# A change to a kernel

A Trainium2 kernel in raw Bass. Each change is traced through the code before it is run; then its result is given, and at the end why.

## The inputs

The reference program's inputs, by name, type and shape:

~~~text
x: float32 [6250, 64]
src: int32 [206250]
dst: int32 [206250]
edge_attr_16: float32 [206250, 16]
edge_attr_32: float32 [206250, 32]
L0_gnn_W1: float32 [80, 64]
L0_gnn_b1: float32 [64]
L0_gnn_Wres: float32 [64, 64]
L0_gnn_bres: float32 [64]
L1_gnn_Wq0: float32 [64, 64]
L1_gnn_bq0: float32 [64]
L1_gnn_Wk0: float32 [64, 64]
L1_gnn_bk0: float32 [64]
L1_gnn_Wv0: float32 [64, 64]
L1_gnn_bv0: float32 [64]
L1_gnn_We0: float32 [32, 64]
L1_gnn_Ws0: float32 [64, 64]
L1_gnn_bs0: float32 [64]
L1_gnn_Wq1: float32 [64, 64]
L1_gnn_bq1: float32 [64]
L1_gnn_Wk1: float32 [64, 64]
L1_gnn_bk1: float32 [64]
L1_gnn_Wv1: float32 [64, 64]
L1_gnn_bv1: float32 [64]
L1_gnn_We1: float32 [32, 64]
L1_gnn_Ws1: float32 [64, 64]
L1_gnn_bs1: float32 [64]
L1_gnn_Wq2: float32 [64, 64]
L1_gnn_bq2: float32 [64]
L1_gnn_Wk2: float32 [64, 64]
L1_gnn_bk2: float32 [64]
L1_gnn_Wv2: float32 [64, 64]
L1_gnn_bv2: float32 [64]
L1_gnn_We2: float32 [32, 64]
L1_gnn_Ws2: float32 [64, 64]
L1_gnn_bs2: float32 [64]
L1_gnn_prelu_a: float32 []
~~~

## The kernel

This version passes the check below. Parts that the changes do not touch are left out, as marked.

~~~python
import numpy as np
from contextlib import ExitStack
import concourse.bass as bass
from concourse import mybir
F32 = mybir.dt.float32
I32 = mybir.dt.int32
I16 = mybir.dt.int16
BF16 = mybir.dt.bfloat16
ALU = mybir.AluOpType
ACT = mybir.ActivationFunctionType
AX = mybir.AxisListType
BIG = 2.0 ** 99
EPS = 1e-5
T = 8
BE = 128 * T
BIAS = 6
W = 42
SL = 4
class Sizes:
    def __init__(self, n, e):
        self.n = n
        self.e = e
        self.blocks = -(-e // BE)
        self.blocks += self.blocks % 2
        self.tiles = -(-(n + 1 + W) // 256) * 2
        self.nc = self.tiles * 128
        self.idle = n + 1
        self.peel = (self.blocks - 4) % 3 + 1
        self.smax = W + self.blocks + -(-(n + 1) // W) + 3 + 3
        assert self.idle + W <= self.nc and self.smax <= 512
class At:
    def __init__(self, i, c):
        self.i, self.c = i, c
    def __add__(self, d):
        return At(self.i, self.c + d)
    def __sub__(self, d):
        return At(self.i, self.c - d)
    @property
    def slot(self):
        return self.c % 3
    def times(self, k, add):
        return self.i * k + (self.c // 3 * k + add)
    def value(self):
        return self.i * 3 + self.c
def gnn_program(nc, z, a):
    ctx = ExitStack()
    with ctx:
        build(nc, z, a, ctx)
def build(nc, z, a, ctx):
    B, NCOL, NT, SM = z.blocks, z.nc, z.tiles, z.smax
    N = z.n
    def sb(name, shape, dt=F32):
        return ctx.enter_context(nc.sbuf_tensor(name, shape, dt))
    def pb(name, shape, dt=F32):
        return ctx.enter_context(nc.psum_tensor(name, shape, dt))
    def sem(name):
        return ctx.enter_context(nc.semaphore(name))
    XR = sb("XR", [128, NT, 64])
    WK = sb("WK", [128, NT, 64])
    hT = sb("hT", [65, NCOL])
    acc = sb("acc", [66, NCOL])
    SQ = sb("SQ", [128, NT, 64])
# ... lines 63 to 96 left out
    G = [Gall[:, 128 * T * u:128 * T * u + 128 * T].rearrange("p (j c) -> p j c", c=128) for u in range(3)]
# ... lines 98 to 103 left out
    O = [sb(f"O{u}", [128, T, W]) for u in range(3)]
    Ob = [sb(f"Ob{u}", [128, T, W], BF16) for u in range(3)]
    db = [sb(f"db{u}", [128, T * 128], I16) for u in range(3)]
    OTs = [sb(f"OTs{u}", [128, T, 128], BF16) for u in range(3)]
    kj = sb("kj", [128, T, 64])
    vj = [sb(f"vj{u}", [128, T, 64]) for u in range(3)]
    vals = [sb(f"vals{u}", [128, T, 66]) for u in range(3)]
    al = [sb(f"al{u}", [128, 2 * T]) for u in range(3)]
    tb = [sb(f"tb{u}", [16, 128]) for u in range(3)]
    flg = [sb(f"flg{u}", [16, 128]) for u in range(3)]
    Fs = sb("Fs", [16, 128])
# ... lines 115 to 121 left out
    X = sb("X", [W, 2, T + 1])
# ... lines 123 to 125 left out
    df = sb("df", [W, 2])
    fb = [sb(f"fb{u}", [W, 66]) for u in range(3)]
    dd = sb("dd", [128, T, 2])
    pE = [pb(f"pE{u}", [128, T * 64]) for u in range(3)]
    pY = pb("pY", [128, 512])
    pQ = pb("pQ", [128, 512])
# ... lines 132 to 139 left out
    def dram(name, shape, dt=F32):
        return nc.dram_tensor(name, shape, dt, kind="Internal").ap()
    PT = dram("PT", [NCOL, 192], BF16)
    D16 = dram("D16", [B, BE], I16)
    KV = [dram(f"KV{l}", [NCOL, 128]) for l in range(3)]
    QT = [dram(f"QT{l}", [NCOL, 192], BF16) for l in range(3)]
    def place(names):
        return {n: k + 1 for k, n in enumerate(names)}
    def row(v, m):
        return v.rearrange("(a m) -> a m", a=1) if m else v
# ... lines 150 to 156 left out
    NWL = 4 + T + 3 * (6 + 4 + 2) + 1
    W_ALL = 16 * NWL
    HB = B // 2
# ... lines 160 to 167 left out
    def sync_setup(e):
# ... lines 169 to 184 left out
        e.dma_start(D16.rearrange("b m -> (b m)").rearrange("(p c) -> p c", p=128), dnarrow).then_inc(s_dn, 16)
        e.dma_start(pra[:, :], a["prelu"].rearrange("(a m) -> a m", a=1).to_broadcast([128, 1])).then_inc(s_w, 16)
    def scalar_setup(e):
        e.dma_start(fl[:, 0, :], a["dst_first"]).then_inc(s_fl, 16)
        e.dma_start(fl[:, 1, :], a["dst_last"]).then_inc(s_fl, 16)
# ... lines 190 to 208 left out
    def vector_setup(e):
# ... lines 210 to 220 left out
        e.wait_ge(su_V, pSV["spanf"])
        e.tensor_scalar(wi[:, 1, :], wf[:, 0, :], 1.0 / W, None, ALU.mult).then_inc(su_V, 1)
        e.wait_ge(su_V, pSV["guess"])
        e.tensor_copy(wf[:, 1, :], wi[:, 1, :]).then_inc(su_V, 1)
        e.wait_ge(su_V, pSV["guessf"])
        e.scalar_tensor_tensor(wf[:, 0, :], wf[:, 1, :], -float(W), wf[:, 0, :], ALU.mult, ALU.add).then_inc(su_V, 1)
        e.wait_ge(su_V, pSV["rest"])
        e.tensor_scalar(wf[:, 2, :], wf[:, 0, :], 0.0, None, ALU.is_lt).then_inc(su_V, 1)
# ... lines 229 to 240 left out
        e.tensor_tensor_scan(pe_[:, 1, 1:B + 1], pe_[:, 3, 0:B], pe_[:, 0, 0:B], 0.0,
                             ALU.mult, ALU.add).then_inc(su_V, 1)
        e.wait_ge(su_V, pSV["scan"])
        e.scalar_tensor_tensor(pe_[:, 2, 0:B], pe_[:, 1, 0:B], -float(W), flf[:, 0, :],
                               ALU.mult, ALU.add).then_inc(su_V, 1)
        e.wait_ge(su_V, pSV["delta"])
        e.tensor_tensor(pe_[:, 0, 0:B - 1], pe_[:, 2, 1:B], pe_[:, 2, 0:B - 1], ALU.subtract).then_inc(su_V, 1)
# ... lines 248 to 253 left out
        for k in range(2):
            e.tensor_scalar(cmp_[0:HB, k, :], iof[0:HB, :], pcol[0:HB, 0, k:k + 1], None,
                            ALU.is_ge).then_inc(su_V, 1)
            e.tensor_scalar(dlh[0:HB, k, :], ones[0:HB, :], pcol[0:HB, 1, k:k + 1], None,
                            ALU.mult).then_inc(su_V, 1)
        e.wait_ge(su_P, pSP["g1"])
        e.wait_ge(su_V, pSV["f0"])
        e.scalar_tensor_tensor(bf[:, :], iof[:, :], float(W), pG[:, 0:SM], ALU.mult, ALU.add).then_inc(su_V, 1)
        e.wait_ge(su_V, pSV["base"])
        e.tensor_scalar(bf[:, :], bf[:, :], f0[:, 0:1], idle, ALU.add, ALU.min).then_inc(su_V, 1)
        e.tensor_scalar(cmp_[:, 0, :], pS[:, 0:SM], float(B), idle, ALU.is_ge, ALU.mult).then_inc(su_V, 1)
        e.wait_ge(su_V, pSV["over"])
        e.tensor_tensor(bf[:, :], bf[:, :], cmp_[:, 0, :], ALU.max).then_inc(su_V, 1)
        e.wait_ge(su_V, pSV["base2"])
        e.tensor_copy(tbl[:, :, 1], bf[:, :]).then_inc(su_V, 1)
        e.tensor_scalar(tbl[:, :, 0], pS[:, 0:SM], float(B - 1), None, ALU.min).then_inc(su_V, 1)
        e.tensor_scalar(n3[:, 0, :], iof[0:1, :], 3.0, 4.0 + z.peel, ALU.mult, ALU.add).then_inc(su_V, 1)
        e.wait_ge(su_V, pSV["n0"])
        e.tensor_scalar(n3[:, 0, :], n3[:, 0, :], pe_[:, 1, B:B + 1], None, ALU.is_le).then_inc(su_V, 1)
# ... lines 273 to 285 left out
        e.wait_ge(su_V, pSV["rowf"])
        e.tensor_scalar(pmf[:, 1:2], pmf[:, 0:1], float(W), -float(W), ALU.is_ge, ALU.mult).then_inc(su_V, 1)
        e.tensor_scalar(pmf[:, 2:3], pmf[:, 0:1], 2.0 * W, -float(W), ALU.is_ge, ALU.mult).then_inc(su_V, 1)
        e.wait_ge(su_V, pSV["row2"])
        e.tensor_tensor(pmf[:, 3:4], pmf[:, 1:2], pmf[:, 2:3], ALU.add).then_inc(su_V, 1)
        e.wait_ge(su_V, pSV["row12"])
        e.tensor_tensor(pmf[:, 0:1], pmf[:, 0:1], pmf[:, 3:4], ALU.add).then_inc(su_V, 1)
        e.tensor_scalar(cmp_[:, 1, 0:W + 1], iof[:, 0:W + 1], 3.0, None, ALU.mult).then_inc(su_V, 1)
        e.wait_ge(su_V, pSV["thirds"])
        e.tensor_scalar(cmp_[:, 1, 0:W + 1], cmp_[:, 1, 0:W + 1], pmf[:, 4:5], None, ALU.is_le).then_inc(su_V, 1)
# ... lines 296 to 303 left out
        for u in range(3):
            e.memset(flg[u][:, :], 0.0).then_inc(su_V, 1)
            e.memset(vals[u][:, :, 64:66], 1.0).then_inc(su_V, 1)
    def tensor_setup(e):
        e.wait_ge(su_V, pSV["step0"])
# ... lines 309 to 322 left out
    NG = -(-NT // 4)
    tiles_of = [min(4, NT - 4 * c) for c in range(NG)]
    PART = 4
# ... lines 326 to 329 left out
    def node_phase(name, kind, w, H, kv, qt):
# ... lines 331 to 338 left out
        for c in range(NG if tables else 0):
            before_qt[c] = qt_landed[c % SL]
            qt_landed[c % SL] += 16
            if kv is not None:
                before_kv[c] = kv_landed[c % SL]
                kv_landed[c % SL] += 16
# ... lines 345 to 351 left out
        else:
            rounds = [(range(*p), (), ()) for p in parts]
        late = range(NG) if kv is not None else ()
        fold_V = ["den", "rcp", "avg", "val"] + {"mid": ["neg", "act"]}.get(kind, ["xr"])
        end_V = fold_V[-1]
        norm_V = ["sum", "mean", "cen", "sq", "ssq", "var", "rstd", "nrm"]
        col_bank = (pE[2], pY)
        kv_bank = (pE[0], pE[1])
        q_bank = (pQ, pE[0] if kv is None else pE[2])
        q_P, q_A, q_V = ["qs"], ["qf", "sk", "hi"], ["rr", "mi", "lo"]
        oV, oP, oA, oG = [], [], [], []
        for n, (fo, co, ta) in enumerate(rounds):
# ... lines 364 to 368 left out
            if norm:
# ... lines 370 to 372 left out
                if fo:
                    oV += [(o, n) for o in norm_V]
                    oA += [("std", n)]
            if tables and not norm:
                for c in co:
                    oP += [("tr", c)]
                    oA += [("col", c)]
            for c in ta:
                if kv is not None:
                    oP += [("mm", c)]
                    oA += [("ev", c)]
# ... lines 384 to 387 left out
        for c in late:
            oP += [(o, c) for o in q_P]
            oA += [(o, c) for o in q_A]
            oV += [(o, c) for o in q_V]
        pV, pP, pA, pG_ = place(oV), place(oP), place(oA), place(oG)
        def round_of(c):
            return next(n for n, r in enumerate(rounds) if c in r[0])
        def cells(c):
            return slice(4 * c, 4 * c + tiles_of[c])
        def cover(c, j):
            return slice(512 * c + 128 * j, 512 * c + 128 * j + 128)
        def tensor(e, ready):
            for s, v in ready:
                e.wait_ge(s, v)
            for n, (fo, co, ta) in enumerate(rounds):
# ... lines 403 to 408 left out
                for c in ta:
                    if kv is not None:
                        rows_P(e, c)
                    else:
# ... lines 413 to 415 left out
        def fold_P(e, c):
            ra = (pS, pG)[c % 2]
            if c >= 2:
                e.wait_ge(own["V"], pV["avg", c - 2])
            for j in range(tiles_of[c]):
                p = e.transpose(ra[:, rows * j:rows * j + rows], acc[0:rows, cover(c, j)], ident[0:rows, 0:rows])
            p.then_inc(own["P"], 1)
        def columns_P(e, c):
# ... lines 424 to 427 left out
            if c >= 2:
                e.wait_ge(own["A"], pA["col", c - 2])
            if norm:
                for j in range(tiles_of[c]):
# ... lines 432 to 437 left out
        def rows_P(e, c):
            e.wait_ge(own["A"], pA["col", c])
            if c >= 2:
                e.wait_ge(own["A"], pA["ev", c - 2])
            for j in range(tiles_of[c]):
                p = e.matmul(kv_bank[c % 2][:, 128 * j:128 * j + 128], hT[:, cover(c, j)], wn[:, w, 0:128],
                             start=True, stop=True)
            p.then_inc(own["P"], 1)
        def query_P(e, c):
            e.wait_ge(own["A"], pA["col", c])
            if c >= 2:
                e.wait_ge(own["A"], pA["sk", c - 2])
            for j in range(tiles_of[c]):
                p = e.matmul(q_bank[c % 2][:, 128 * j:128 * j + 128], hT[:, cover(c, j)], wn[:, w, 128:256],
                             start=True, stop=True)
            p.then_inc(own["P"], 1)
        def scalar(e, ready):
            for s, v in ready:
                e.wait_ge(s, v)
            for n, (fo, co, ta) in enumerate(rounds):
                if norm:
                    for c in co:
                        columns_A(e, c)
                    if fo:
                        ts = slice(4 * fo[0], min(4 * fo[-1] + 4, NT))
                        e.wait_ge(own["V"], pV["var", n])
                        e.activation(st[:, 2, ts], st[:, 1, ts], ACT.Sqrt).then_inc(own["A"], 1)
                if tables and not norm:
                    for c in co:
                        columns_A(e, c)
                for c in ta:
                    if kv is not None:
                        rows_A(e, c)
                    else:
# ... lines 472 to 474 left out
        def columns_A(e, c):
            e.wait_ge(own["P"], pP["tr", c])
            if norm:
                e.activation(hT[0:64, 512 * c:512 * c + 128 * tiles_of[c]],
                             col_bank[c % 2][0:64, 0:128 * tiles_of[c]], func).then_inc(own["A"], 1)
                return
            h2 = tiles_of[c] // 2
            cols = hT[0:64, 512 * c:512 * c + 256 * h2].rearrange("p (h k n) -> p h k n", h=h2, k=2)
            halves = [col_bank[c % 2][64 * k:64 * k + 64, 0:128 * h2].rearrange("p (h n) -> p h n", h=h2)
                      for k in range(2)]
            e.activation(cols[:, :, 0, :], halves[0], func)
            e.activation(cols[:, :, 1, :], halves[1], func).then_inc(own["A"], 1)
        def rows_A(e, c):
            g, m = c % SL, tiles_of[c]
            if before_kv[c]:
                e.wait_ge(s_kv[g], before_kv[c])
            e.wait_ge(own["P"], pP["mm", c])
            e.activation(stg[:, g, 0:m, 0:128], kv_bank[c % 2][:, 0:128 * m].rearrange("p (t c) -> p t c", t=m),
                         ACT.Copy).then_inc(own["A"], 1)
        def query_A(e, c):
            g, m = c % SL, tiles_of[c]
            both = q_bank[c % 2][:, 0:128 * m].rearrange("p (t c) -> p t c", t=m)
            if c >= SL:
                e.wait_ge(own["V"], pV["lo", c - SL])
            e.wait_ge(own["P"], pP["qs", c])
            e.activation(stg[:, g, 0:m, 128:192], both[:, :, 0:64], ACT.Copy).then_inc(own["A"], 1)
            e.activation(SQ[:, cells(c), :], both[:, :, 64:128], ACT.Copy).then_inc(own["A"], 1)
            if before_qt[c]:
                e.wait_ge(s_qt[g], before_qt[c])
            e.wait_ge(own["A"], pA["qf", c])
            e.activation(stq[:, g, 0:m, 0:64], stg[:, g, 0:m, 128:192], ACT.Copy).then_inc(own["A"], 1)
        def sync(e):
            if kv is not None:
                for c in range(NG):
                    e.wait_ge(own["A"], pA["ev", c])
                    e.dma_start(kv[512 * c:512 * c + 128 * tiles_of[c], :].rearrange("(t p) c -> p t c", p=128),
                                stg[:, c % SL, 0:tiles_of[c], 0:128]).then_inc(s_kv[c % SL], 16)
            for c in range(NG):
                e.wait_ge(own["V"], pV["lo", c])
                e.dma_start(qt[512 * c:512 * c + 128 * tiles_of[c], :].rearrange("(t p) c -> p t c", p=128),
                            stq[:, c % SL, 0:tiles_of[c], :]).then_inc(s_qt[c % SL], 16)
        def pool(e):
            for c in range(NG):
                e.wait_ge(own["P"], pP["ftr", c])
                e.memset(acc[:, 512 * c:512 * c + 128 * tiles_of[c]], 0.0).then_inc(own["G"], 1)
# ... lines 520 to 533 left out
        def fold_V_ops(e, c):
# ... lines 535 to 544 left out
            e.tensor_tensor(
                val.rearrange("p t (h c) -> p t h c", h=H), pr[:, :, 0:64].rearrange("p t (h c) -> p t h c", h=H),
                den.unsqueeze(3).to_broadcast([128, m, H, 64 // H]), ALU.mult).then_inc(own["V"], 1)
            e.wait_ge(own["V"], pV["avg", c])
            e.tensor_tensor(val, val, skip, ALU.add).then_inc(own["V"], 1)
            e.wait_ge(own["V"], pV["val", c])
            if kind == "mean":
                e.scalar_tensor_tensor(xr, val, 0.0, xr, ALU.max, ALU.add).then_inc(own["V"], 1)
            elif kind == "last":
                e.tensor_tensor(xr, xr, val, ALU.add).then_inc(own["V"], 1)
            else:
                e.tensor_scalar(skip, val, 0.0, pra[:, 0:1], ALU.min, ALU.mult).then_inc(own["V"], 1)
                e.wait_ge(own["V"], pV["neg", c])
                e.scalar_tensor_tensor(val, val, 0.0, skip, ALU.max, ALU.add).then_inc(own["V"], 1)
        def norm_V_ops(e, n, fo):
            ts = slice(4 * fo[0], min(4 * fo[-1] + 4, NT))
            wide = [st[:, k, ts].unsqueeze(2).to_broadcast([128, ts.stop - ts.start, 64]) for k in range(4)]
            if folds:
                e.wait_ge(own["V"], pV[end_V, fo[-1]])
            e.tensor_reduce(st[:, 0, ts], XR[:, ts, :], AX.X, ALU.add).then_inc(own["V"], 1)
            e.wait_ge(own["V"], pV["sum", n])
            e.tensor_scalar(st[:, 0, ts], st[:, 0, ts], 1.0 / 64, None, ALU.mult).then_inc(own["V"], 1)
            e.wait_ge(own["V"], pV["mean", n])
            e.tensor_tensor(WK[:, ts, :], XR[:, ts, :], wide[0], ALU.subtract).then_inc(own["V"], 1)
            e.wait_ge(own["V"], pV["cen", n])
            e.tensor_tensor(SQ[:, ts, :], WK[:, ts, :], WK[:, ts, :], ALU.mult).then_inc(own["V"], 1)
            e.wait_ge(own["V"], pV["sq", n])
            e.tensor_reduce(st[:, 1, ts], SQ[:, ts, :], AX.X, ALU.add).then_inc(own["V"], 1)
            e.wait_ge(own["V"], pV["ssq", n])
            e.tensor_scalar(st[:, 1, ts], st[:, 1, ts], 1.0 / 64, EPS, ALU.mult, ALU.add).then_inc(own["V"], 1)
            e.wait_ge(own["A"], pA["std", n])
            e.reciprocal(st[:, 3, ts], st[:, 2, ts]).then_inc(own["V"], 1)
            e.wait_ge(own["V"], pV["rstd", n])
            e.tensor_tensor(WK[:, ts, :], WK[:, ts, :], wide[3], ALU.mult).then_inc(own["V"], 1)
        def query_V(e, c):
            g, m4 = c % SL, tiles_of[c]
            hi, lo, mi = (stq[:, g, 0:m4, 64 * k:64 * k + 64] for k in range(3))
            rr = rq[:, g, 0:m4, :]
            e.wait_ge(own["A"], pA["hi", c])
            e.tensor_tensor(rr, stg[:, g, 0:m4, 128:192], hi, ALU.subtract).then_inc(own["V"], 1)
            e.wait_ge(own["V"], pV["rr", c])
            e.tensor_copy(mi, rr).then_inc(own["V"], 1)
            e.wait_ge(own["V"], pV["mi", c])
            e.tensor_tensor(lo, rr, mi, ALU.subtract).then_inc(own["V"], 1)
        done = {k: (own[k], len(o)) for k, o in zip("VPAG", (oV, oP, oA, oG))}
        part_end = [pV[end_V, c1 - 1] if folds else 0 for c0, c1 in parts]
        return dict(V=vector, P=tensor, A=scalar, G=pool, S=sync, done=done,
                    kv_tables=list(zip(s_kv, kv_stored)), q_tables=list(zip(s_qt, qt_stored)),
                    parts=[(own["V"], v) for v in part_end])
    spare = sem("spare")
    def edge_pass(name, kind, l, heads, qtab, kvtab, eat):
        H, C = heads, 64 // heads
        scale = 1.0 / float(np.sqrt(np.float32(C)))
        att = kind == "att"
        AR = 64 + H
        if att:
            order = {
                "V": ["A kj", "A vj", "B fhi", "B fm", "B flo", "B cr", "Z OT", "A prod", "A alpha", "C d1", "C d",
                      "Z cont", "Z last", "A flag", "A O", "B X", "B Mhi", "B Mm", "B Mlo", "B df", "C vals",
                      "D facc", "D acc", "A scan"],
                "P": ["B Fb", "A q", "D agg7", "B Mn", "Z e", "A aT", "B Me"],
                "A": ["A tb", "A lb", "A Ob", "C w", "B fb", "B fbw"],
            }
        else:
            order = {
                "V": ["C acc", "Z O", "Z OT"],
                "P": ["A e", "B agg7", "A q"],
                "A": ["A relu"],
            }
        FULL = "ZABCD" if att else "ZABC"
        DRAIN = ("ABCD", "BCD", "CD", "D") if att else ("ABC", "BC", "C")
        lead = {"Z": 2, "A": 1, "B": 0, "C": -1, "D": -2}
        prog = {k: sem(f"{name}_{k}") for k in "VPA"}
        s_i = [sem(f"{name}_i{u}") for u in range(3)]
        s_e = [sem(f"{name}_e{u}") for u in range(3)]
        s_l = [sem(f"{name}_l{u}") for u in range(3)]
        s_g = [sem(f"{name}_g{u}") for u in range(3)] if att else None
        s_d = None if att else [sem(f"{name}_d{u}") for u in range(3)]
        stage = {k: {o[2:]: o[0] for o in order[k]} for k in order}
        pos = {k: {o[2:]: n for n, o in enumerate(order[k])} for k in order}
        K = {k: len(order[k]) for k in order}
        NL = 6 if att else 1
        sums = [pG, pG, pG] if att else [pG, pQ, pY]
        def val(k, o, s):
            t4 = s + (BIAS - lead[stage[k][o]])
            return t4.times(3 * K[k], 0) + (t4.c % 3) * K[k] + pos[k][o] + 1
        def after(e, k, o, s):
            e.wait_ge(prog[k], val(k, o, s))
        def opening(s):
            return isinstance(s.i, int) and s.c <= 1
        def hold(e):
            e.sem_inc(spare, 1)
        def ge16(e, sems, per, s):
            e.wait_ge(sems[s.slot], s.times(16 * per, 16 * per))
        def v_O(e, s):
            u = s.slot
            if att:
                after(e, "P", "agg7", s - 3)
            else:
                ge16(e, s_i, 1, s)
            return e.scalar_tensor_tensor(
                O[u][:, :, :], sdn[u][:, T:2 * T].unsqueeze(2).to_broadcast([128, T, W]),
                bf[:, bass.ds(s.value(), 1)],
                iof[:, 0:W].unsqueeze(1).to_broadcast([128, T, W]), ALU.subtract, ALU.is_equal)
        def v_OT(e, s):
            u = s.slot
            if att:
                ge16(e, s_l, NL, s)
            else:
                ge16(e, s_d, 1, s)
            return e.tensor_scalar(OTs[u][:, :, :].rearrange("p j m -> p (j m)"), db[u][:, :],
                                   bfp[:, bass.ds(s.value(), 1)], None, ALU.is_equal)
        def v_last(e, s):
            u = s.slot
            ge16(e, s_i, 1, s)
            return e.tensor_tensor(lm[u][:, :], sdn[u][:, T:2 * T], sdn[u][:, 2 * T:3 * T], ALU.not_equal)
        def v_cont(e, s):
            u, before = s.slot, (s - 1).slot
            if isinstance(s.i, int) and s.i == 0 and s.c == 0:
                return e.memset(cont[u][:, :], 0.0)
            return e.tensor_scalar(cont[u][:, :], sdn[before][:, 2 * T - 1:2 * T],
                                   bf[:, bass.ds(s.value(), 1)], None, ALU.is_equal)
        def v_kj(e, s):
            u = s.slot
            ge16(e, s_g, T, s)
            after(e, "V", "vals", s - 3)
            if opening(s):
                after(e, "P", "e", s)
            return e.tensor_tensor(kj[:, :, :], G[u][:, :, 0:64],
                                   pE[u][:, :].rearrange("p (j c) -> p j c", c=64), ALU.add)
        def v_vj(e, s):
            u = s.slot
            return e.tensor_tensor(vj[u][:, :, :], G[u][:, :, 64:128],
                                   pE[u][:, :].rearrange("p (j c) -> p j c", c=64), ALU.add)
        def v_prod(e, s):
            after(e, "V", "kj", s)
            after(e, "P", "q", s)
            return e.tensor_tensor(kj[:, :, :], kj[:, :, :], pQ[:, :].rearrange("p (j c) -> p j c", c=64), ALU.mult)
        def v_alpha(e, s):
            u = s.slot
            after(e, "V", "prod", s)
            return e.tensor_reduce(al[u][:, 0:H * T].rearrange("p (h j) -> p j h", h=H),
                                   kj[:, :, :].rearrange("p j (h c) -> p j h c", h=H), AX.X, ALU.add)
        def v_flag(e, s):
            u = s.slot
            after(e, "A", "tb", s)
            return e.tensor_tensor(flg[u][0:H * T, 1:128], tb[u][0:H * T, 0:127], tb[u][0:H * T, 1:128],
                                   ALU.subtract)
        def v_scan(e, s):
            u = s.slot
            if opening(s):
                after(e, "V", "flag", s)
            after(e, "P", "aT", s)
            return e.tensor_tensor_scan(Fs[0:H * T, :], flg[u][0:H * T, :], pAT[0:H * T, :], -BIG, ALU.add, ALU.max)
        def masked(e, s, out):
            return e.tensor_tensor(out, pFb[:, 0:H * T].rearrange("p (h j) -> p j h", h=H),
                                   lm[s.slot][:, :].unsqueeze(2).to_broadcast([128, T, H]), ALU.mult)
        def v_fhi(e, s):
            after(e, "P", "Fb", s)
            return masked(e, s, fw[s.slot][:, :, 0:H])
        def v_fm(e, s):
            return masked(e, s, fm[:, :, 0:H])
        def v_flo(e, s):
            u = s.slot
            after(e, "V", "fm", s)
            return e.tensor_tensor(fw[u][:, :, H:2 * H], fm[:, :, 0:H], fw[u][:, :, 0:H], ALU.subtract)
        pmn = pMn[:, 0:(T + 1) * 3 * H].rearrange("p (j h) -> p j h", h=3 * H)
        pme = pMe[:, 0:T * 3 * H].rearrange("p (j h) -> p j h", h=3 * H)
        def v_cr(e, s):
            u = s.slot
            return e.tensor_scalar(cr[:, 0:3 * H], pme[:, T - 1, :], cont[u][:, 0:1], None, ALU.mult)
        def v_X(e, s):
            after(e, "P", "Mn", s)
            return e.tensor_reduce(X[:, 0:H, :], pmn.rearrange("p j (k h) -> p h j k", h=H), AX.X, ALU.add)
        def v_Mhi(e, s):
            after(e, "V", "X", s)
            return e.tensor_reduce(Mb[:, 0:H], X[:, 0:H, :], AX.X, ALU.max)
        def v_Mm(e, s):
            return e.tensor_reduce(Mm[:, 0:H], X[:, 0:H, :], AX.X, ALU.max)
        def v_Mlo(e, s):
            after(e, "V", "Mm", s)
            return e.tensor_tensor(Mb[:, H:2 * H], Mm[:, 0:H], Mb[:, 0:H], ALU.subtract)
        def v_df(e, s):
            return e.tensor_tensor(df[:, 0:H], X[:, 0:H, T], Mm[:, 0:H], ALU.subtract)
        def v_d1(e, s):
            u = s.slot
            return e.tensor_tensor(d1[:, :, 0:H], al[u][:, 0:H * T].rearrange("p (h j) -> p j h", h=H),
                                   pme[:, :, 0:H], ALU.subtract)
        def v_d(e, s):
            after(e, "V", "d1", s)
            return e.tensor_tensor(dd[:, :, 0:H], d1[:, :, 0:H], pme[:, :, H:2 * H], ALU.subtract)
        def v_vals(e, s):
            u = s.slot
            after(e, "A", "w", s)
            return e.tensor_tensor(
                vals[u][:, :, 0:64].rearrange("p j (h c) -> p j h c", h=H),
                vj[u][:, :, :].rearrange("p j (h c) -> p j h c", h=H),
                vals[u][:, :, 64:64 + H].unsqueeze(3).to_broadcast([128, T, H, C]), ALU.mult)
        clipped = "the setup clips every entry of the table to this range"
        def base_at(e, s):
            return nc.values_load(tbl[0:1, bass.ds(s.value(), 1), 1], [e.engine], min_val=0, max_val=z.idle,
                                  skip_runtime_bounds_check_because=clipped)
        def block_of(e, s):
            return nc.values_load(tbl[0:1, bass.ds(s.value(), 1), 0], [e.engine], min_val=0, max_val=B - 1,
                                  skip_runtime_bounds_check_because=clipped)
        def place_of(e, s):
            _, (b, base) = nc.values_load_multi_w_load_instructions(
                tbl[0:1, bass.ds(s.value(), 1), :], [e.engine], min_val=0, max_val=z.idle,
                skip_runtime_bounds_check_because=clipped)
            return nc.s_assert_within(b, 0, B - 1, skip_runtime_bounds_check_because=clipped), base
        base_of = {}
        def v_facc(e, s):
            base_of[s.c] = base_at(e, s)
            c = acc[0:AR, bass.ds(base_of[s.c], 1)]
            return e.tensor_scalar(c, c, pFac[0:AR, :], None, ALU.mult)
        def v_acc(e, s):
            if att:
                after(e, "V", "facc", s)
            else:
                base_of[s.c] = base_at(e, s)
                after(e, "V", "acc", s - 1)
                after(e, "P", "agg7", s)
            c = acc[0:AR, bass.ds(base_of[s.c], W)]
            return e.tensor_tensor(c, c, sums[s.slot][0:AR, 0:W], ALU.add)
        def p_e0(e, s):
            u = s.slot
            ge16(e, s_e, 1, s)
            if att:
                return e.matmul(pE[u][:, 0:256], ea[u][:, 0:128], bd32[:, l, :], start=True, stop=True)
            return e.matmul(pE[u][:, :], ea[u][:, 0:128], bd16[:, :], start=True, stop=False)
        def p_e1(e, s):
            u = s.slot
            return e.matmul(pE[u][:, 256:512], ea[u][:, 128:256], bd32[:, l, :], start=True, stop=True)
        def p_OT(e, s, m):
            u = s.slot
            if m == 0:
                after(e, "A", "Ob", s)
                hold(e)
            return e.transpose(pOT[:, 128 * m:128 * m + 128], Ob[u][:, m, :, :].rearrange("p a b -> p (a b)"), idb[:, :])
        def p_q(e, s, j):
            u = s.slot
            if j == 0 and att and opening(s):
                after(e, "V", "OT", s)
                hold(e)
            if j == 0 and not att:
                after(e, "V", "OT", s)
                hold(e)
                ge16(e, s_l, NL, s)
                hold(e)
            out = pQ if att else pE[u]
            return e.matmul(out[:, 64 * j:64 * j + 64], OTs[u][:, j, :], qw[u][:, :],
                            start=att, stop=att or j == T - 1)
        def p_aT(e, s):
            u = s.slot
            after(e, "V", "alpha", s)
            hold(e)
            return e.transpose(pAT[0:H * T, :], al[u][:, 0:H * T], ident[:, :])
        def p_Fb(e, s):
            after(e, "V", "scan", s)
            hold(e)
            return e.transpose(pFb[:, 0:H * T], Fs[0:H * T, :], ident[0:H * T, 0:H * T])
        def p_Mc(e, s):
            return e.matmul(pMn[:, 0:(T + 1) * 3 * H], onb[0:1, :], cb[0:1, H - 1, 0:(T + 1) * 3 * H],
                            start=True, stop=False)
        def p_Mn(e, s, j):
            u = s.slot
            if j == 0:
                if opening(s):
                    after(e, "A", "Ob", s)
                    hold(e)
                after(e, "V", "cr", s)
                hold(e)
            lhs = cmb[:, :] if j == T else Ob[u][:, j, :]
            rhs = cr[:, 0:3 * H] if j == T else fw[u][:, j, 0:3 * H]
            return e.matmul(pmn[:, j, :], lhs, rhs, start=False, stop=j == T)
        def p_Me(e, s, j):
            u = s.slot
            if j == 0:
                after(e, "V", "Mlo", s)
                hold(e)
            return e.matmul(pme[:, j, :], OTs[u][0:W, j, :], Mb[:, 0:3 * H],
                            start=True, stop=True)
        def p_agg(e, s, j):
            u = s.slot
            if j == 0 and not att:
                after(e, "A", "relu", s)
            return e.matmul(sums[u][0:AR, 0:W], vals[u][:, j, 0:AR], O[u][:, j, :], start=j == 0, stop=j == T - 1)
        def p_fac(e, s):
            return e.matmul(pFac[0:AR, :], fb[s.slot][:, 0:AR], e0[0:W, :], start=True, stop=True)
        def a_tb(e, s):
            u = s.slot
            ge16(e, s_l, NL, s)
            return e.activation(tb[u][0:H * T, :], dr[u][0:H * T, :], ACT.Identity, scale=BIG)
        def a_lb(e, s):
            u = s.slot
            after(e, "V", "O", s)
            return e.activation(fw[u][:, :, 2 * H:3 * H], lm[u][:, :].unsqueeze(2).to_broadcast([128, T, H]),
                                ACT.Copy, scale=BIG)
        def a_Ob(e, s):
            u = s.slot
            return e.activation(Ob[u][:, :, :], O[u][:, :, :], ACT.Copy)
        def a_fb(e, s):
            after(e, "V", "df", s)
            return e.activation(
                fb[s.slot][:, 0:64].rearrange("p (h c) -> p h c", h=H),
                df[:, 0:H].unsqueeze(2).to_broadcast([W, H, C]), ACT.Exp, scale=scale)
        def a_fbw(e, s):
            return e.activation(fb[s.slot][:, 64:64 + H], df[:, 0:H], ACT.Exp, scale=scale)
        def a_w(e, s):
            u = s.slot
            return e.activation(vals[u][:, :, 64:64 + H], dd[:, :, 0:H], ACT.Exp, scale=scale)
        def a_relu(e, s):
            u = s.slot
            after(e, "P", "q", s)
            return e.activation(vals[u][:, :, 0:64], pE[u][:, :].rearrange("p (j c) -> p j c", c=64), ACT.Relu)
        def missing(e, k, t, first, last):
            t4 = t + BIAS
            n, m = pos[k][first], pos[k][last] + 1
            e.wait_ge(prog[k], t4.times(3 * K[k], 0) + t4.c % 3 * K[k] + n)
            e.sem_inc(prog[k], m - n)
        def vector_step(e, t, on):
            pV = prog["V"]
            zt, at, bt, ct, dt = t + 2, t + 1, t, t - 1, t - 2
            if not att:
                if "C" in on:
                    v_acc(e, ct).then_inc(pV, 1)
                else:
                    missing(e, "V", t, "acc", "acc")
                if "Z" in on:
                    v_O(e, zt).then_inc(pV, 1)
                    v_OT(e, zt).then_inc(pV, 1)
                else:
                    missing(e, "V", t, "O", "OT")
                return
            if "A" in on:
                v_kj(e, at).then_inc(pV, 1)
                v_vj(e, at).then_inc(pV, 1)
            else:
                missing(e, "V", t, "kj", "vj")
            if "B" in on:
                v_fhi(e, bt).then_inc(pV, 1)
                v_fm(e, bt).then_inc(pV, 1)
                v_flo(e, bt).then_inc(pV, 1)
                v_cr(e, bt).then_inc(pV, 1)
            else:
                missing(e, "V", t, "fhi", "cr")
            if "Z" in on:
                v_OT(e, zt).then_inc(pV, 1)
            else:
                missing(e, "V", t, "OT", "OT")
            if "A" in on:
                v_prod(e, at).then_inc(pV, 1)
                v_alpha(e, at).then_inc(pV, 1)
            else:
                missing(e, "V", t, "prod", "alpha")
            if "C" in on:
                if "B" not in on:
                    after(e, "P", "Me", ct)
                v_d1(e, ct).then_inc(pV, 1)
                v_d(e, ct).then_inc(pV, 1)
            else:
                missing(e, "V", t, "d1", "d")
            if "Z" in on:
                v_cont(e, zt).then_inc(pV, 1)
                v_last(e, zt).then_inc(pV, 1)
            else:
                missing(e, "V", t, "cont", "last")
            if "A" in on:
                v_flag(e, at).then_inc(pV, 1)
                v_O(e, at).then_inc(pV, 1)
            else:
                missing(e, "V", t, "flag", "O")
            if "B" in on:
                v_X(e, bt).then_inc(pV, 1)
                v_Mhi(e, bt).then_inc(pV, 1)
                v_Mm(e, bt).then_inc(pV, 1)
                v_Mlo(e, bt).then_inc(pV, 1)
                if "A" not in on:
                    after(e, "A", "fbw", bt - 1)
                v_df(e, bt).then_inc(pV, 1)
            else:
                missing(e, "V", t, "X", "df")
            if "C" in on:
                v_vals(e, ct).then_inc(pV, 1)
            else:
                missing(e, "V", t, "vals", "vals")
            if "D" in on:
                if "A" not in on:
                    after(e, "P", "agg7", dt)
                if "C" not in on:
                    after(e, "V", "acc", dt - 1)
                v_facc(e, dt).then_inc(pV, 1)
                v_acc(e, dt).then_inc(pV, 1)
            else:
                missing(e, "V", t, "facc", "acc")
            if "A" in on:
                v_scan(e, at).then_inc(pV, 1)
            else:
                missing(e, "V", t, "scan", "scan")
        def tensor_step(e, t, on):
            pP = prog["P"]
            zt, at, bt, dt = t + 2, t + 1, t, t - 2
            if not att:
                if "A" in on:
                    p_e0(e, at).then_inc(pP, 1)
                else:
                    missing(e, "P", t, "e", "e")
                if "B" in on:
                    for j in range(T - 1):
                        p_agg(e, bt, j)
                    p_agg(e, bt, T - 1).then_inc(pP, 1)
                else:
                    missing(e, "P", t, "agg7", "agg7")
                if "A" in on:
                    for j in range(T - 1):
                        p_q(e, at, j)
                    p_q(e, at, T - 1).then_inc(pP, 1)
                else:
                    missing(e, "P", t, "q", "q")
                return
            if "B" in on:
                p_Fb(e, bt).then_inc(pP, 1)
            else:
                missing(e, "P", t, "Fb", "Fb")
            if "A" in on:
                for j in range(T - 1):
                    p_q(e, at, j)
                p_q(e, at, T - 1).then_inc(pP, 1)
            else:
                missing(e, "P", t, "q", "q")
            if "D" in on:
                after(e, "V", "acc", dt - 1)
                hold(e)
                p_fac(e, dt)
                for j in range(T - 1):
                    p_agg(e, dt, j)
                p_agg(e, dt, T - 1).then_inc(pP, 1)
            else:
                missing(e, "P", t, "agg7", "agg7")
            if "B" in on:
                p_Mc(e, bt)
                for j in range(T):
                    p_Mn(e, bt, j)
                p_Mn(e, bt, T).then_inc(pP, 1)
            else:
                missing(e, "P", t, "Mn", "Mn")
            if "Z" in on:
                p_e0(e, zt)
                p_e1(e, zt).then_inc(pP, 1)
            else:
                missing(e, "P", t, "e", "e")
            if "A" in on:
                p_aT(e, at).then_inc(pP, 1)
            else:
                missing(e, "P", t, "aT", "aT")
            if "B" in on:
                for j in range(T - 1):
                    p_Me(e, bt, j)
                p_Me(e, bt, T - 1).then_inc(pP, 1)
            else:
                missing(e, "P", t, "Me", "Me")
        def scalar_step(e, t, on):
            pA = prog["A"]
            at, bt, ct = t + 1, t, t - 1
            if "A" in on:
                a_tb(e, at).then_inc(pA, 1)
                a_lb(e, at).then_inc(pA, 1)
                a_Ob(e, at).then_inc(pA, 1)
            else:
                missing(e, "A", t, "tb", "Ob")
            if "C" in on:
                if "A" not in on:
                    after(e, "V", "d", ct)
                a_w(e, ct).then_inc(pA, 1)
            else:
                missing(e, "A", t, "w", "w")
            if "B" in on:
                a_fb(e, bt).then_inc(pA, 1)
                a_fbw(e, bt).then_inc(pA, 1)
            else:
                missing(e, "A", t, "fb", "fbw")
        def scalar_mean(e, begin):
            for s, v in begin:
                e.wait_ge(s, v)
            e.sem_inc(prog["A"], (BIAS - 2) * K["A"])
            n = count_of(e)
            missing(e, "A", At(0, -2), "relu", "relu")
            for c in range(3):
                load_db(e, At(0, c), block_of(e, At(0, c)))
            for c in range(3, 3 + z.peel):
                load_db(e, At(0, c), block_of(e, At(0, c)))
                a_relu(e, At(0, c - 3)).then_inc(prog["A"], 1)
            with e.Fori(0, n) as i:
                for c in range(3 + z.peel, 6 + z.peel):
                    load_db(e, At(i, c), block_of(e, At(i, c)))
                    a_relu(e, At(i, c - 3)).then_inc(prog["A"], 1)
            for c in range(z.peel, 3 + z.peel):
                a_relu(e, At(n, c)).then_inc(prog["A"], 1)
            missing(e, "A", At(n, 2 + z.peel), "relu", "relu")
            missing(e, "A", At(n, 3 + z.peel), "relu", "relu")
            e.wait_ge(prog["A"], val_end("A", n))
            hold(e)
        def count_of(e):
            return e.value_load(ntr[0:1, 0:1], min_val=(B - 3 - z.peel) // 3, max_val=(SM - 3 - z.peel) // 3)
        def val_end(k, n):
            return n * (3 * K[k]) + (BIAS + (5 if att else 4) + z.peel) * K[k]
        def vector(e, begin):
            for s, v in begin:
                e.wait_ge(s, v)
            e.sem_inc(prog["V"], (BIAS - 2) * K["V"])
            n = count_of(e)
            vector_step(e, At(0, -2), "Z")
            vector_step(e, At(0, -1), "ZA")
            vector_step(e, At(0, 0), "ZAB")
            vector_step(e, At(0, 1), "ZABC")
            for c in range(2, 1 + z.peel):
                vector_step(e, At(0, c), FULL)
            with e.Fori(0, n) as i:
                for c in range(1 + z.peel, 4 + z.peel):
                    vector_step(e, At(i, c), FULL)
            for c, on in enumerate(DRAIN, 1 + z.peel):
                vector_step(e, At(n, c), on)
            e.wait_ge(prog["V"], val_end("V", n))
            hold(e)
        def tensor(e, begin):
            for s, v in begin:
                e.wait_ge(s, v)
            e.sem_inc(prog["P"], (BIAS - 2) * K["P"])
            n = count_of(e)
            tensor_step(e, At(0, -2), "Z")
            tensor_step(e, At(0, -1), "ZA")
            tensor_step(e, At(0, 0), "ZAB")
            tensor_step(e, At(0, 1), "ZABC")
# ... lines 1078 to 1084 left out
            e.wait_ge(prog["P"], val_end("P", n))
            hold(e)
        def scalar(e, begin):
            for s, v in begin:
                e.wait_ge(s, v)
            e.sem_inc(prog["A"], (BIAS - 2) * K["A"])
# ... lines 1091 to 1102 left out
            e.wait_ge(prog["A"], val_end("A", n))
            hold(e)
        def fresh(s):
            return isinstance(s.i, int) and s.c < 3
        def load_ids(e, s, b=None):
            u = s.slot
            b = block_of(e, s) if b is None else b
            if att and not fresh(s):
                after(e, "V", "O", s - 3)
                hold(e)
            elif not fresh(s):
                after(e, "V", "O", s - 3)
                hold(e)
            e.dma_start(sdn[u][:, :], a["sdn"][bass.ds(b, 1)].rearrange("a p c -> (a p) c")).then_inc(s_i[u], 16)
        def load_ea(e, s, b):
            u = s.slot
            if not att and not fresh(s):
                after(e, "P", "e", s - 3)
                hold(e)
            e.dma_start(ea[u][:, 0:eat.shape[2]], eat[bass.ds(b, 1)].rearrange("a p c -> (a p) c")).then_inc(s_e[u], 16)
        def load_db(e, s, b):
            u = s.slot
            if not att and not fresh(s):
                after(e, "V", "OT", s - 3)
                hold(e)
            e.dma_start(db[u][:, :], D16[bass.ds(b, 1), :].to_broadcast([128, T * 128])).then_inc((s_l if att else s_d)[u], 16)
        def load_rows(e, s, b, base):
            u = s.slot
            if not att:
                after(e, "P", "q", s - 3)
                hold(e)
            if att:
                for k in range(3):
# ... lines 1136 to 1159 left out
        def sync_step(e, s):
            b, base = place_of(e, s)
            if att:
                load_ids(e, s, b)
                load_ea(e, s, b)
                load_db(e, s, b)
            else:
                load_ea(e, s, b)
            load_rows(e, s, b, base)
        def sync(e, ready):
            n = count_of(e)
            for s, v in ready:
                e.wait_ge(s, v)
            for c in range(3):
                load_rows(e, At(0, c), *first_places[c])
            for c in range(3, 3 + z.peel):
                sync_step(e, At(0, c))
            with e.Fori(0, n) as i:
                for c in range(3 + z.peel, 6 + z.peel):
                    sync_step(e, At(i, c))
        def pool_step(e, s):
            b = block_of(e, s)
            load_ids(e, s, b)
        def pool_ids(e, begin, ready):
            for s, v in begin:
                e.wait_ge(s, v)
            n = count_of(e)
            for c in range(3 + z.peel):
                pool_step(e, At(0, c))
            with e.Fori(0, n) as i:
                for c in range(3 + z.peel, 6 + z.peel):
                    pool_step(e, At(i, c))
        gates = {0: ("P", "aT", 3)}
        AHEAD = 2
        def gathers(e, s):
            u = s.slot
            ge16(e, s_i, 1, s)
            hold(e)
            for j in range(T):
                if isinstance(s.i, int):
                    if j == 0 and not fresh(s):
                        after(e, "V", "vj", s - 3)
                        hold(e)
                elif j in gates:
                    engine, op, behind = gates[j]
                    after(e, engine, op, s - behind)
                    hold(e)
                e.indirect_dma_start(G[u][:, j, :], None, kvtab,
                                     bass.IndirectOffsetOnAxis(ap=sdn[u][:, j:j + 1], axis=0)).then_inc(s_g[u], 16)
        def pool(e, begin, ready):
            n = count_of(e)
            for s, v in ready:
                e.wait_ge(s, v)
            for c in range(3 * AHEAD + 3 + z.peel):
                gathers(e, At(0, c))
            with e.Fori(AHEAD, n) as i:
                for c in range(3 + z.peel, 6 + z.peel):
                    gathers(e, At(i, c))
        return dict(V=vector, P=tensor, A=scalar if att else scalar_mean, S=sync, E=sync_edges, G=pool if att else pool_ids)
# ... lines 1219 to 1222 left out
    for l in range(3):
        H = 2 if l < 2 else 1
# ... lines 1225 to 1229 left out
    before = [mean_end, att_end[0], att_end[1]]
# ... lines 1231 to 1257 left out
    def _(e):
        pool_setup(e)
        mean_pass["G"](e, [tables_in], [(s_dn, 16)])
        mean_end["G"](e)
        for l in range(3):
            att_pass[l]["G"](e, [], before[l]["kv_tables"] + [tables_in])
            att_end[l]["G"](e)
    @block.scalar
    def _(e):
        scalar_setup(e)
        first["A"](e, [])
        mean_pass["A"](e, [tables_in, (s_dn, 16)])
        mean_end["A"](e, [])
        for l in range(3):
            att_pass[l]["A"](e, [(Mb_V, l + 1)])
            att_end[l]["A"](e, [])
# ... lines 1274 to 1288 left out
    def _(e):
        tensor_setup(e)
        first["P"](e, [(su_G, pSG["hone"]), (s_w, W_ALL)])
        mean_pass["P"](e, [(s_w, W_ALL), first["done"]["V"], first["done"]["A"], (su_V, len(pSV))])
        mean_end["P"](e, [(fold_V, 1)])
        for l in range(3):
            att_pass[l]["P"](e, [(Mb_V, l + 1), before[l]["done"]["A"], before[l]["done"]["V"]])
            att_end[l]["P"](e, [(fold_V, l + 2)])
# ... lines 1297 to 1324 left out
def arrays_of(inputs, z):
    out = layout(*(np.asarray(inputs[k]) for k in ("x", "src", "dst", "edge_attr_16", "edge_attr_32")), z)
    for k in ("W1", "b1", "Wres", "bres"):
        out[k] = np.asarray(inputs["L0_gnn_" + k])
    for l in range(3):
        for k in ("Wq", "bq", "Wk", "bk", "Wv", "bv", "We", "Ws", "bs"):
            out[f"{k}{l}"] = np.asarray(inputs[f"L1_gnn_{k}{l}"])
    out["prelu"] = np.asarray(inputs["L1_gnn_prelu_a"]).reshape(1)
    return out
def kernel(**inputs):
    import concourse.bacc as bacc
    from concourse.bass_utils import run_bass_kernel_spmd
    z = Sizes(inputs["x"].shape[0], inputs["src"].shape[0])
    arrays = arrays_of(inputs, z)
    nc = bacc.Bacc("TRN2", target_bir_lowering=False, num_devices=1)
    a = {k: nc.dram_tensor(f"in_{k}", v.shape, mybir.dt.from_np(v.dtype), kind="ExternalInput").ap()
         for k, v in arrays.items()}
    a["out"] = nc.dram_tensor("out_0", (z.n, 64), F32, kind="ExternalOutput").ap()
    gnn_program(nc, z, a)
    r = run_bass_kernel_spmd(nc, [{f"in_{k}": v for k, v in arrays.items()}], core_ids=[0])
    return r.results[0]["out_0"]
~~~

## The check

Each version is built for the chip and then run in the instruction-level simulator with its race detector on. The run must end, and the outputs must be finite and agree with the reference within bounds. A version can fail by a data race, a semaphore race, a deadlock, NaN or inf, wrong values, a read of memory that it has not written, or a refusal by the build. The simulator fills memory that was never written with NaN and refuses most reads of bytes that still belong to an earlier tile.

## Change 1, to the kernel above

~~~diff
--- before.py
+++ after.py
@@ -603,7 +603,7 @@
                       "Z cont", "Z last", "A flag", "A O", "B X", "B Mhi", "B Mm", "B Mlo", "B df", "C vals",
                       "D facc", "D acc", "A scan"],
                 "P": ["B Fb", "A q", "D agg7", "B Mn", "Z e", "A aT", "B Me"],
-                "A": ["A tb", "A lb", "A Ob", "C w", "B fb", "B fbw"],
+                "A": ["A tb", "C w", "C wide", "A lb", "A Ob", "B fb", "B fbw"],
             }
         else:
             order = {
@@ -733,13 +733,15 @@
         def v_d(e, s):
             after(e, "V", "d1", s)
             return e.tensor_tensor(dd[:, :, 0:H], d1[:, :, 0:H], pme[:, :, H:2 * H], ALU.subtract)
+        def weights(s):
+            return pE[(s + 1).slot][:, 0:H * T].rearrange("p (j h) -> p j h", h=H)
         def v_vals(e, s):
             u = s.slot
-            after(e, "A", "w", s)
+            after(e, "A", "wide", s)
             return e.tensor_tensor(
                 vals[u][:, :, 0:64].rearrange("p j (h c) -> p j h c", h=H),
                 vj[u][:, :, :].rearrange("p j (h c) -> p j h c", h=H),
-                vals[u][:, :, 64:64 + H].unsqueeze(3).to_broadcast([128, T, H, C]), ALU.mult)
+                weights(s).unsqueeze(3).to_broadcast([128, T, H, C]), ALU.mult)
         clipped = "the setup clips every entry of the table to this range"
         def base_at(e, s):
             return nc.values_load(tbl[0:1, bass.ds(s.value(), 1), 1], [e.engine], min_val=0, max_val=z.idle,
@@ -809,9 +811,8 @@
         def p_Mn(e, s, j):
             u = s.slot
             if j == 0:
-                if opening(s):
-                    after(e, "A", "Ob", s)
-                    hold(e)
+                after(e, "A", "Ob", s)
+                hold(e)
                 after(e, "V", "cr", s)
                 hold(e)
             lhs = cmb[:, :] if j == T else Ob[u][:, j, :]
@@ -853,6 +854,8 @@
         def a_w(e, s):
             u = s.slot
             return e.activation(vals[u][:, :, 64:64 + H], dd[:, :, 0:H], ACT.Exp, scale=scale)
+        def a_wide(e, s):
+            return e.activation(weights(s), dd[:, :, 0:H], ACT.Exp, scale=scale)
         def a_relu(e, s):
             u = s.slot
             after(e, "P", "q", s)
@@ -1008,16 +1011,19 @@
             at, bt, ct = t + 1, t, t - 1
             if "A" in on:
                 a_tb(e, at).then_inc(pA, 1)
+            else:
+                missing(e, "A", t, "tb", "tb")
+            if "C" in on:
+                after(e, "V", "d", ct)
+                a_w(e, ct).then_inc(pA, 1)
+                a_wide(e, ct).then_inc(pA, 1)
+            else:
+                missing(e, "A", t, "w", "wide")
+            if "A" in on:
                 a_lb(e, at).then_inc(pA, 1)
                 a_Ob(e, at).then_inc(pA, 1)
             else:
-                missing(e, "A", t, "tb", "Ob")
-            if "C" in on:
-                if "A" not in on:
-                    after(e, "V", "d", ct)
-                a_w(e, ct).then_inc(pA, 1)
-            else:
-                missing(e, "A", t, "w", "w")
+                missing(e, "A", t, "lb", "Ob")
             if "B" in on:
                 a_fb(e, bt).then_inc(pA, 1)
                 a_fbw(e, bt).then_inc(pA, 1)
~~~

### Trace

1. The hunks, in order.
- The attention "A" order becomes tb, w, wide, lb, Ob, fb, fbw. K["A"] goes from 6 to 7, which alters the values of semaphore prog["A"].
- `weights(s)` names columns 0:H*T of `pE[(s + 1).slot]`. `v_vals` waits for "wide" and takes its weights from there.
- `p_Mn` at j == 0 waits for Ob on every block, not only in the opening.
- `a_wide` is a second Exp of `dd`, written to `weights(s)`.
- `scalar_step` issues tb, then waits for d and issues w and wide, then lb and Ob, then fb and fbw, with the `missing` ranges split to match.

2. Count of prog["A"]. Positions are tb 0, w 1, wide 2, lb 3, Ob 4, fb 5, fbw 6. A FULL step emits seven increments in that order. A step without C calls `missing(..., "w", "wide")`, with n=1, m=3 and increment 2. Without A, tb adds 1 and lb..Ob adds 2 (n=3, m=5). Without B, 2 are added from n=5. Every combination gives seven. The prologue increment and `val_end` both use K["A"]. With BIAS 6, wide(s) has t4 = s+7 and Ob(s) has t4 = s+5. At step t, block t-1's wide gives t+6, and block t+1's Ob also gives t+6. These match the emission. The body of `scalar` is partly left out, so its calls are not judged. Only ScalarE increments this semaphore in the printed lines, so no mixed producers appear.

3. Which pE slot is live? At step t, TensorE writes e(t+2) into pE[(t+2)%3], VectorE reads e(t+1) in kj and vj from pE[(t+1)%3], and ScalarE writes weights(t-1) into pE[t%3]. For t=1 the slots are 0, 2, 1; for t=2 they are 1, 0, 2; for t=7 they are 0, 2, 1. Each pE is [128,512] fp32, 2 KiB, so a full bank each. Within one step these writes of e and of weights and the reads in kj and vj stand on three banks. The question is skew between engines.

4. Can wide(t-1) overwrite e(t) before it is read? kj(t) and vj(t) run in VectorE step t-1. The new unconditional `after(e, "V", "d", ct)` waits for d(t-1) in VectorE step t, which lies later in the semaphore count. At t=1: e(1) is written at step -1, vj(1) runs at step 0, wide(0) writes pE[1] after d(0) at step 1. The order holds there, in a middle step and in the drain, because that wait is no longer conditional.

5. Can TensorE write e(t+3) into pE[t%3] while vals(t-1) still reads it? That matmul is in TensorE step t+1. The step begins with p_Fb(t+1), whose wait is `after(e, "V", "scan", s)` on scan(t+1). VectorE emits scan(t+1) last in step t, behind `v_vals(e, ct)`. At t=1, e(4) goes to pE[1] in step 2 after Fb(2) waited for scan(2), so vals(0) is complete. wide is complete too, since vals waited for it. The Trainium skill states that a collision is per bank and quadrant, reads included; this wait keeps both engines off the bank. In the drain there is no Z, hence no such e write.

6. Can kj at step t still trust e(t+1) outside the opening? scan(t) in VectorE step t-1 waits for aT(t), which TensorE issues after e(t+1) in step t-1. That chain is untouched.

7. Operand legality. `a_wide` reads SBUF fp32 and writes fp32 PSUM, one of ScalarE's permitted destinations. `v_vals` has one input in SBUF (vj) and one in PSUM, within the limit of one PSUM tensor input, and writes SBUF. The view is [128,T,H] with H*T at most 16 of 512 columns, broadcast over C. Both weight copies come from the same Exp with the same scale, so numerator and denominator agree.

8. dd is a single buffer. w and wide read it in ScalarE step t; v_d(t) rewrites it in VectorE step t+1. vals(t-1) at the end of step t waits for wide, the later reader. An old wait on w alone would have left wide open; the quoted `after(e, "A", "wide", s)` covers it.

9. w now precedes lb and Ob. Who used the old order? Formerly a completed w(t-2) meant Ob(t) was complete, and Mn(t) reached that through vals and cr. That implication is gone, and the now unconditional `after(e, "A", "Ob", s)` replaces it. lb stands before Ob, so columns 2H:3H of fw are covered by the same value.

10. Does w formerly borrow an agg wait from lb's wait on O? w(t-1) writes vals[(t-1)%3], last read by agg(t-4) in TensorE step t-2. Waiting for d(t-1) in VectorE step t implies O(t) of step t-1, which waited for agg7(t-3). That is beyond agg7(t-4). agg(t-1) in TensorE step t+1 waits for acc(t-2), emitted after vals(t-1) in step t, so both column ranges are ready.

11. Other reuse by ScalarE order.
- lm of block t+1 is read by lb in step t and rewritten by last(t+4) in VectorE step t+2. vals in step t+1 waits for wide of ScalarE step t+1, later than lb of step t.
- Ob and fw of block t+1 follow the wait for O(t+1); their former reader Mn(t-2) was already awaited by X(t-2).
- df is guarded by flag, which waits for tb of the next step; tb remains first, behind fbw. The drain uses the explicit fbw wait.
- fb(t) is read by p_fac in TensorE step t+2. acc(t-1) in VectorE step t+1 follows vals(t), which waits for wide(t), issued after fb(t).

12. Cycle search. ScalarE step t needs d(t-1). VectorE reaches it with Fb(t), q(t+1) and Me(t-1), none of which needs w(t-1) or Ob(t+1). Its flag(t+1) needs only tb(t+1), issued before the new wait. O(t+1) needs agg7(t-2) in TensorE step t, before Mn(t). Mn(t) needs Ob(t) of ScalarE step t-1, which needs O(t) of VectorE step t-1. No edge returns. At t=0, Ob(0) comes from step -1 with A on. The last B step takes Ob from the preceding ABCD step.

13. Phase boundary. kv_bank and col_bank reuse pE after an attention pass. Printed `rows_P` waits for A col of the new phase, downstream of new folds on VectorE, behind its `val_end` wait. The bodies of `columns_P` and `fold_V_ops` are partly left out, so the col_bank entry is seen only in part; the printed start of the phase's tensor work is gated by fold_V. The next pass's e(0) waits for the previous phase's done values.

14. Weighing: no fault was found in the printed lines. The riskiest access is wide's write and vals' read of pE[t%3], between e(t) and e(t+3). It is closed in front by `after(e, "V", "d", ct)` and behind by p_Fb's wait for scan. The next is Mn reading Ob, closed by its unconditional wait. Among what remains open are the unseen parts of `scalar`, `load_rows`, `columns_P` and `fold_V_ops`. The forecast is that the version passes.

Verdict before the run: it passes the check (chance of passing: 88 in 100).

### Result

The version passed the check. It also gave the right result on a Trainium2 chip.

## Why change 1 passed

A near version failed with a data race:

~~~text
RaceCondition: Single-core race (core 0)
READ(fw2) without proper synchronization with prior op WRITE(fw2) which is Activation instruction #543, but this READ is only synchronized with Activation instructions through #542.
Prior Instruction I-3396 : ACT Activation wait:S[a0_V]>=183 out=[dt.bfloat16@fw2_set+4:[[64, 128], [8, 8], [1, 2]]] in=[dt.float32@lm2_set:[[8, 128], [1, 8], [0, 2]], 0, 633825300114114700000000000000, 0] func=ActivationFunctionType.Copy  update:S[a0_A]++1
[cut]
~~~

From that version to this one:

~~~diff
--- before.py
+++ after.py
@@ -812,7 +812,6 @@
             u = s.slot
             if j == 0:
-                if opening(s):
-                    after(e, "A", "Ob", s)
-                    hold(e)
+                after(e, "A", "Ob", s)
+                hold(e)
                 after(e, "V", "cr", s)
                 hold(e)
~~~

The riskiest place is `p_Mn`'s read of `fw` and `Ob`. In the kernel before the change ScalarE step t-1 issues lb(t) and Ob(t) before w(t-2). `vals(t-2)` waits for w and stands before cr(t) on VectorE, so `after(e, "V", "cr", s)` covered both writes past the opening. The change puts w and wide ahead of lb and Ob, and that cover ends. The now unconditional `after(e, "A", "Ob", s)` restores it; Ob follows lb, so it covers both.

The near version had that wait only under `if opening(s):`, which means blocks 0 and 1. Its message names an Activation Copy of `lm2` into `fw2_set+4` with scale 2^99: this is `a_lb`. With K["V"] = 24 and O at position 14, `a0_V>=183` is (2+5)*24+15, hence block 2, the first one outside the opening. The reader is likely Mn(2). The chain vals(0), cr(2) reaches wide(0), at A value 52; lb(2) is 53. That fits #542 synchronized and #543 not.

The rule comes from the message: this read must be synchronized with Activation instructions through the write, #543; a wait on a later one, as on Ob here, gives that too. The order of the increments comes from the code.

The other new access, `weights(s)` in pE, is held by `after(e, "V", "d", ct)` in front and by Fb's wait for scan behind.

The trace in hindsight. The forecast was right. Step 9 decided it: it found that w now precedes lb and Ob, that the implied order through vals and cr is lost, and that the unconditional Ob wait covers lb too. The near version's message bears this out. Recounted: seven A increments per step, pE slots 0, 2, 1 at t=1 and t=7 and 1, 0, 2 at t=2, and lead sums s+7 and s+5. Step 13 rested partly on the left-out lines of columns_P and fold_V_ops, and step 2 left the scalar body unjudged. The pass settles both doubts for the checker. The chip run gave the right result, which does not by itself prove every order.

To carry over. When instructions on one engine are reordered, list each wait elsewhere that relied on a later instruction's completion to imply an earlier one. For each, check that a wait or a chain of waits, in steady state and not only in the opening, replaces the lost implication.
